# A change to a kernel

A Trainium2 kernel in Tile for eight cores. Each change is traced through the code before it is run; then its result is given, and at the end why.

## The inputs

From the reference program:

~~~python
kernel_name = 'mk_seq_preln_d1_jaxref_r4_d279df'
_drawn_inputs = setup_float32
def setup_float32(seed: int=0):
    np.random.seed(seed)
    _w = jnp.asarray
    def _L0_attn_setup():
        import jax, jax.numpy as jnp
        import numpy as np
        N_HEADS = 16
        def _rope_tables(C, d_head):
            i = jnp.arange(d_head // 2, dtype=jnp.float32)
            theta = jnp.power(10000.0, -2.0 * (i - 1.0) / d_head)
            ang = jnp.arange(C, dtype=jnp.float32)[:, None] * theta[None, :]
            return (jnp.cos(ang), jnp.sin(ang))
        def _rotate(t, cos, sin):
            te, to = (t[..., 0::2], t[..., 1::2])
            re = te * cos - to * sin
            ro = te * sin + to * cos
            return jnp.stack([re, ro], axis=-1).reshape(t.shape)
        key = jax.random.key(0)
        k1, k2, k3 = jax.random.split(key, 3)
        B, C, D = (2, 512, 256)
        x = jax.random.normal(k1, (B, C, D), dtype=jnp.float32)
        Wqkv = jax.random.normal(k2, (D, 3 * D), dtype=jnp.float32) * 0.02
        Wout = jax.random.normal(k3, (D, D), dtype=jnp.float32) * 0.02
        bout = jnp.zeros((D,), dtype=jnp.float32)
        return {'x': x, 'Wqkv': Wqkv, 'Wout': Wout, 'bout': bout}
    _L0_attn_in = _L0_attn_setup()
    def _L0_ffn_setup():
        import jax, jax.numpy as jnp
        import numpy as np
        D_MODEL = 256
        EXPERT_DIM = 128
        N_EXPERTS = 8
        TOP_K = 2
        def _sq_relu(h):
            return jnp.square(jax.nn.relu(h))
        key = jax.random.key(0)
        ks = jax.random.split(key, 6)
        s = 0.02
        x = jax.random.normal(ks[0], (2, 512, D_MODEL), dtype=jnp.float32)
        Ws1 = jax.random.normal(ks[1], (D_MODEL, EXPERT_DIM), dtype=jnp.float32) * s
        Ws2 = jax.random.normal(ks[2], (EXPERT_DIM, D_MODEL), dtype=jnp.float32) * s
        W1 = jax.random.normal(ks[3], (N_EXPERTS, D_MODEL, EXPERT_DIM), dtype=jnp.float32) * s
        W2 = jax.random.normal(ks[4], (N_EXPERTS, EXPERT_DIM, D_MODEL), dtype=jnp.float32) * s
        Wr = jax.random.normal(ks[5], (D_MODEL, N_EXPERTS), dtype=jnp.float32) * s
        return {'x': x, 'Ws1': Ws1, 'Ws2': Ws2, 'W1': W1, 'W2': W2, 'Wr': Wr}
    _L0_ffn_in = _L0_ffn_setup()
    _d = {'L0_attn_x': _L0_attn_in['x'], 'L0_attn_Wqkv': _L0_attn_in['Wqkv'], 'L0_attn_Wout': _L0_attn_in['Wout'], 'L0_attn_bout': _L0_attn_in['bout'], 'L0_ffn_Ws1': _L0_ffn_in['Ws1'], 'L0_ffn_Ws2': _L0_ffn_in['Ws2'], 'L0_ffn_W1': _L0_ffn_in['W1'], 'L0_ffn_W2': _L0_ffn_in['W2'], 'L0_ffn_Wr': _L0_ffn_in['Wr']}
    _x0 = _d['L0_attn_x']
    _d['L0_attn_x'] = jax.random.normal(jax.random.fold_in(jax.random.key(0), 1), (8, 1024, 256), dtype=_x0.dtype)
    del _x0
    return _d
def setup_float32(seed=0):
    import zlib
    import numpy as np
    out = dict(_drawn_inputs(seed))
    spreads = {'L0_attn_bout': (0.0, 0.1)}
    factors = {}
    for name, (base, spread) in spreads.items():
        noise = np.random.default_rng([zlib.crc32(name.encode()), seed]).standard_normal(out[name].shape)
        drawn = base * np.exp(spread * noise) if base else spread * noise
        out[name] = jnp.asarray(drawn.astype(out[name].dtype))
    for name, factor in factors.items():
        out[name] = (out[name] * factor).astype(out[name].dtype)
    return out
def setup_inputs():
    return {k: jnp.asarray(v).astype(jnp.bfloat16) for k, v in setup_float32(0).items()}
~~~

## The kernel

This version passes the check below. Lines that stand in the diff are not repeated here, as marked.

~~~python
# ... lines 1 to 13 stand in the diff
    return {"L0_attn_x": (CORES, None, None)}
def _tables():
    i = np.arange(DH // 2, dtype=np.float32)
    theta = np.power(np.float32(10000.0), np.float32(-2.0) * (i - np.float32(1.0)) / np.float32(DH)).astype(np.float32)
    ang = (np.arange(C, dtype=np.float32)[:, None] * theta[None, :]).astype(np.float32)
    cos, sin = np.cos(ang.astype(np.float64)), np.sin(ang.astype(np.float64))
    cs = np.zeros((32, C), np.float32)
    for d in range(DH):
        cs[d] = cos[:, d // 2]
# ... lines 23 to 68 stand in the diff
        tc.tile_pool(name="exps", bufs=4) as ep,
        tc.tile_pool(name="work", bufs=2) as wp,
# ... lines 71 to 382 stand in the diff
~~~

## The check

Each version is built for the chip and then run in the instruction-level simulator with its race detector on. The run must end, and the outputs must be finite and agree with the reference within bounds. A version can fail by a data race, a semaphore race, a deadlock, NaN or inf, wrong values, a read of memory that it has not written, or a refusal by the build. The simulator fills memory that was never written with NaN and refuses most reads of bytes that still belong to an earlier tile. Tile gives a tile its slot at its first write; tiles of one tag take their slots in the order in which the code first writes them, while other ready work may be reordered; a deadlock over slots is found when the kernel is built.

## Change 1, to the kernel above

~~~diff
--- before.py
+++ after.py
@@ -1,13 +1,16 @@
+import ml_dtypes
 import numpy as np
 from concourse import mybir, bass
 import concourse.tile as tile
 AF = mybir.ActivationFunctionType
 ALU = mybir.AluOpType
+ET = mybir.EngineType
 F32 = mybir.dt.float32
 BF = mybir.dt.bfloat16
 C, D, H, DH, E, F = 1024, 256, 16, 16, 8, 128
 CORES = ("core_a", "core_b", "hbm")
-CHUNKS = [(0, 4), (4, 3), (7, 1)]
+CHUNKS = [(0, 2), (2, 2), (4, 2), (6, 1), (7, 1)]
+STREAM = [(0, 0), (1, 0), (0, 1), (1, 1), (0, 2), (1, 2), (0, 3), (1, 3)] + [(c, g) for c in (2, 3, 4) for g in range(4)]
 BIG = 1.0e30
 EPS = 1e-5
 def input_shard_spec():
@@ -23,46 +26,50 @@
         cs[16 + d] = (-1.0 if d % 2 == 0 else 1.0) * sin[:, d // 2]
     cs = np.tile(cs, (4, 1))
     ident = np.eye(128, dtype=np.float32)
+    perm = np.zeros((128, 128), np.float32)
+    for b in range(4):
+        for j in range(16):
+            perm[32 * b + j, 32 * b + j] = 1.0
+            perm[32 * b + (j ^ 1), 32 * b + 16 + j] = 1.0
     r = np.arange(128)
     dup = ((r[:, None] // 32 == r[None, :] // 32) & (r[:, None] % 16 == r[None, :] % 16)).astype(np.float32)
     sel = np.zeros((128, 8, 128), np.float32)
     for e in range(8):
-        sel[e, e, :] = BIG
-    return np.concatenate([ident, dup, cs, sel.reshape(128, -1)], axis=1)
-def _head_banks(q0, nq):
-    den = [("d", kt, qt) for kt in range(8) for qt in range(q0, q0 + nq)]
-    num = [("n", kt, qt) for kt in range(q0 + nq) for qt in range(max(q0, kt), q0 + nq)]
-    blocks = den + num
-    odd = len(blocks) % 4
-    half = [blocks[:odd]] if odd else []
-    rest = blocks[odd:]
-    return half, [rest[i:i + 4] for i in range(0, len(rest), 4)]
-def _group_tiles(q0, nq):
-    half, full = _head_banks(q0, nq)
-    nxt = [0] * 4
-    def take(r):
-        b = (r, full[nxt[r]])
-        nxt[r] += 1
-        return b
-    tiles = []
-    if half:
-        h = half[0]
-        tiles.append([take(0), take(1), (2, h)])
-        tiles.append([take(3), take(0), (1, h)])
-        tiles.append([take(2), take(3), (0, h)])
-        tiles.append([take(1), take(2), (3, h)])
-    rest = []
-    r = 0
-    while any(nxt[k] < len(full) for k in range(4)):
-        if nxt[r] < len(full):
-            rest.append(take(r))
-        r = (r + 1) % 4
-    tiles += [rest[i:i + 3] for i in range(0, len(rest), 3)]
+        sel[e, e, :] = -BIG
+    bf = ml_dtypes.bfloat16
+    small = np.concatenate([ident, perm, dup], axis=1).astype(bf)
+    return small, cs.astype(bf), sel.reshape(128, -1)[:8].astype(bf)
+def _group_tiles(q0, nq, plain_first=False):
+    segs = [("d", kt, q0, nq) for kt in range(8)]
+    segs += [("n", kt, max(q0, kt), q0 + nq - max(q0, kt)) for kt in range(q0 + nq)]
+    banks, cur, used = [], [], 0
+    for s in segs:
+        if used + s[3] > 4:
+            banks.append((cur, used))
+            cur, used = [], 0
+        cur.append(s + (used * 128,))
+        used += s[3]
+    banks.append((cur, used))
+    full = [(r, b, u) for b, u in banks if u == 4 for r in range(4)]
+    rag = [(r, b, u) for b, u in banks if u < 4 for r in range(4)]
+    assert len(rag) in (0, 4)
+    if not rag:
+        return [full[i:i + 3] for i in range(0, len(full), 3)]
+    if plain_first:
+        assert len(full) == 16
+        return [full[i:i + 3] for i in range(0, 15, 3)] + [[full[15], rag[0]], rag[1:]]
+    front, back = full[:-8], full[-8:]
+    tiles = [front[i:i + 3] for i in range(0, len(front), 3)]
+    for i, r in enumerate((2, 0, 3, 1)):
+        tiles.append([back[2 * i], back[2 * i + 1], rag[r]])
     return tiles
 def kernel(tc, ins, outs):
     nc = tc.nc
     out = outs[0]
-    tab_d = nc.inline_tensor(_tables(), name="tables") if False else nc.inline_tensor(_tables())
+    small_n, cs_n, sel_n = _tables()
+    small_d = nc.inline_tensor(small_n)
+    cs_d = nc.inline_tensor(cs_n)
+    sel_d = nc.inline_tensor(sel_n)
     x_d = ins["L0_attn_x"]
     with (
         tc.tile_pool(name="const", bufs=1) as cp,
@@ -71,312 +78,349 @@
         tc.tile_pool(name="sc", bufs=2, space=bass.MemoryType.PSUM) as scp,
         tc.tile_pool(name="yb", bufs=1, space=bass.MemoryType.PSUM) as ybp,
         tc.tile_pool(name="ms", bufs=1, space=bass.MemoryType.PSUM) as msp,
+        tc.manual_schedule(engines={ET.PE, ET.Activation}),
     ):
         x_sb = cp.tile([128, 8, D], BF, name="x_sb")
         xv = x_d[0].rearrange("(t p) d -> p t d", p=128)
-        for t in range(8):
-            (nc.sync if t % 2 == 0 else nc.scalar).dma_start(out=x_sb[:, t, :], in_=xv[:, t, :])
         wqkv = cp.tile([128, 2, 3 * D], BF, name="wqkv")
-        nc.sync.dma_start(out=wqkv[:], in_=ins["L0_attn_Wqkv"][:, :].rearrange("(k p) n -> p k n", p=128))
-        tab = cp.tile([128, 128 + 128 + C + 8 * 128], BF, name="tab")
-        nc.gpsimd.dma_start(out=tab[:], in_=tab_d[:, :])
-        ident, dup = tab[:, 0:128], tab[:, 128:256]
-        cs = tab[:, 256:256 + C]
-        sel = tab[:, 256 + C:].rearrange("p (e f) -> p e f", e=8)
-        wout = cp.tile([128, 2, D], BF, name="wout")
+        wv = ins["L0_attn_Wqkv"][:, :].rearrange("(k p) n -> p k n", p=128)
+        small = cp.tile([128, 384], BF, name="small")
+        cs = cp.tile([128, C], BF, name="cs")
+        nc.sync.dma_start(out=x_sb[:, 0:2, :], in_=xv[:, 0:2, :])
+        nc.scalar.dma_start(out=wqkv[:], in_=wv)
+        nc.gpsimd.dma_start(out=small[:], in_=small_d[:, :])
+        for t in range(1, 4):
+            nc.sync.dma_start(out=x_sb[:, 2 * t:2 * t + 2, :], in_=xv[:, 2 * t:2 * t + 2, :])
+        nc.sync.dma_start(out=cs[:], in_=cs_d[:, :])
+        ident, perm, dup = small[:, 0:128], small[:, 128:256], small[:, 256:384]
+        eps = cp.tile([128, 8], F32, name="eps")
+        nc.vector.memset(eps[:], EPS)
+        mhalf = cp.tile([128, 8], F32, name="mhalf")
+        nc.vector.memset(mhalf[:], -0.5)
+        warm = cp.tile([128, 8], F32, name="warm")
+        nc.scalar.activation(warm[:], eps[:], AF.Exp)
+        ones = cp.tile([128, 128], BF, name="ones")
+        nc.vector.memset(ones[:], 1.0)
+        def rstd_of(mv, n):
+            ve = wp.tile([128, 8], F32, name="ve")
+            nc.vector.tensor_scalar(ve[:, :n], mv[:, :n, 1], EPS, None, op0=ALU.add)
+            rs = wp.tile([128, 8], F32, name="rs")
+            nc.gpsimd.tensor_tensor(rs[:, :n], ve[:, :n], mhalf[:, :n], op=ALU.pow)
+            return rs
+        def norm(src, n):
+            st = wp.tile([128, 2, 6], F32, name="st")
+            mv = wp.tile([128, 2, 2], F32, name="mv")
+            for j in range(n):
+                nc.vector.bn_stats(st[:, j, :], src[:, j, :])
+                nc.vector.bn_aggr(mv[:, j, :], st[:, j, :])
+            rs = rstd_of(mv, n)
+            xn = wp.tile([128, 2, D], BF, name="xn")
+            for j in range(n):
+                nc.vector.tensor_scalar(xn[:, j, :], src[:, j, :], mv[:, j, 0:1], rs[:, j:j + 1], op0=ALU.subtract, op1=ALU.mult)
+            return xn
+        raw = cp.tile([128, 4, 2, C], BF, name="raw")
+        qp = cp.tile([128, 4, C], BF, name="qp")
+        kp = cp.tile([128, 4, C], BF, name="kp")
+        kd = cp.tile([128, 4, C], BF, name="kd")
+        v = cp.tile([128, 8, H, 32], BF, name="v")
+        xnT = cp.tile([128, 2, C], BF, name="xnT")
+        kraw, qraw = raw[:, :, 1, :], raw[:, :, 0, :]
+        def misc():
+            return msp.tile([128, 512], F32, name="mst", tag="ms")
+        def proj_mm(g, s, c0, n, ps):
+            for k in range(2):
+                for r in range(4):
+                    h = 4 * g + r
+                    nc.tensor.matmul(ps[32 * r:32 * r + 32, :n], wqkv[:, k, s * D + h * 16:s * D + h * 16 + 32], xnT[:, k, c0:c0 + n], start=k == 0, stop=k == 1)
+        def proj(g, s, hf):
+            ps = misc()
+            proj_mm(g, s, hf * 512, 512, ps)
+            nc.vector.tensor_copy(raw[:, g, s, hf * 512:(hf + 1) * 512], ps[:])
+        def permute(g, s, hf):
+            sl = slice(hf * 512, (hf + 1) * 512)
+            ps = misc()
+            nc.tensor.matmul(ps[:], perm, raw[:, g, s, sl], start=True, stop=True)
+            nc.vector.tensor_tensor((qp, kp)[s][:, g, sl], ps[:], cs[:, sl], op=ALU.mult)
+        def kdup(g, hf):
+            sl = slice(hf * 512, (hf + 1) * 512)
+            ps = misc()
+            nc.tensor.matmul(ps[:], dup, kp[:, g, sl], start=True, stop=True)
+            nc.vector.tensor_copy(kd[:, g, sl], ps[:])
+        def vproj(t2):
+            ps = misc()
+            for j in range(2):
+                t = t2 * 2 + j
+                for k in range(2):
+                    nc.tensor.matmul(ps[:, j * 256:(j + 1) * 256], xnT[:, k, t * 128:(t + 1) * 128], wqkv[:, k, 2 * D:], start=k == 0, stop=k == 1)
+            nc.vector.tensor_copy(v[:, t2 * 2:t2 * 2 + 2, :, 0:16], ps[:].rearrange("p (t h d) -> p t h d", t=2, h=H))
+        first = scp.tile([128, 3, 512], F32, name="sct", tag="sc")
+        def quarter(t):
+            xn = norm(x_sb[:, 2 * t:2 * t + 2, :], 2)
+            tp = misc()
+            tp = tp[:].bitcast(BF).rearrange("p (k t) -> p k t", k=4)
+            for j in range(2):
+                for k in range(2):
+                    nc.tensor.transpose(tp[:, k, j * 128:(j + 1) * 128], xn[:, j, k * 128:(k + 1) * 128], ident)
+            nc.vector.tensor_copy(xnT[:, :, t * 256:(t + 1) * 256], tp[:, 0:2, :])
+            if t == 0:
+                proj_mm(0, 1, 0, 256, first[:, 0, :])
+                proj_mm(0, 0, 0, 256, first[:, 1, :])
+                nc.vector.tensor_copy(raw[:, 0, 1, 0:256], first[:, 0, 0:256])
+                nc.scalar.copy(raw[:, 0, 0, 0:256], first[:, 1, 0:256])
+            else:
+                ps = misc() if t == 3 else ybp.tile([128, 512], F32, name="ybt", tag="yb")
+                proj_mm(0, 1, t * 256, 256, ps)
+                nc.vector.tensor_copy(raw[:, 0, 1, t * 256:(t + 1) * 256], ps[:, 0:256])
+        def proj_q1():
+            ps = misc()
+            proj_mm(0, 0, 256, 256, ps)
+            nc.vector.tensor_copy(raw[:, 0, 0, 256:512], ps[:, 0:256])
+        quarter(0)
+        wout = cp.tile([128, 4, D], BF, name="wout")
         bout = cp.tile([1, D], BF, name="bout")
         w1 = cp.tile([128, 9, 2, F], BF, name="w1")
         w2 = cp.tile([128, 9, D], BF, name="w2")
         wr = cp.tile([128, 2, E], BF, name="wr")
-        zero = cp.tile([128, 512], BF, name="zero")
-        nc.vector.memset(zero[:], 0.0)
-        ones = cp.tile([128, 128], BF, name="ones")
-        nc.vector.memset(ones[:], 1.0)
-        eps = cp.tile([128, 8], F32, name="eps")
-        nc.vector.memset(eps[:], EPS)
-        mhalf = cp.tile([128, 8], F32, name="mhalf")
-        nc.vector.memset(mhalf[:], -0.5)
-        wqk = cp.tile([128, 2, 2, H, 32], BF, name="wqk")
-        for s in range(2):
-            for k in range(2):
-                src = wqkv[:, k, s * D:(s + 1) * D].rearrange("p (h i two) -> p h i two", h=H, two=2)
-                dst = wqk[:, s, k].rearrange("p h (b i two) -> p h b i two", b=2, two=2)
-                eng = nc.gpsimd
-                eng.tensor_copy(dst[:, :, 0].rearrange("p h i two -> p h (i two)"), src.rearrange("p h i two -> p h (i two)"))
-                eng.tensor_copy(dst[:, :, 1, :, 0], src[:, :, :, 1])
-                eng.tensor_copy(dst[:, :, 1, :, 1], src[:, :, :, 0])
-        def rstd_of(mv, n):
-            ve = wp.tile([128, 8], F32, name="ve")
-            nc.gpsimd.tensor_tensor(ve[:, :n], mv[:, :n, 1], eps[:, :n], op=ALU.add)
-            rs = wp.tile([128, 8], F32, name="rs")
-            nc.gpsimd.tensor_tensor(rs[:, :n], ve[:, :n], mhalf[:, :n], op=ALU.pow)
-            return rs
-        xnT = cp.tile([128, 2, C], BF, name="xnT")
-        trp = [scp.tile([128, 3, 512], F32, name="sct", tag="sc") for _ in range(1)][0]
-        for hf in range(2):
-            st = wp.tile([128, 4, 6], F32, name="st")
-            mv = wp.tile([128, 4, 2], F32, name="mv")
-            for j in range(4):
-                nc.vector.bn_stats(st[:, j, :], x_sb[:, hf * 4 + j, :])
-                nc.vector.bn_aggr(mv[:, j, :], st[:, j, :])
-            rs = rstd_of(mv, 4)
-            xn = wp.tile([128, 4, D], BF, name="xn")
-            tpb = trp[:, hf, :].bitcast(BF).rearrange("p (k t) -> p k t", k=2)
-            for j in range(4):
-                nc.vector.tensor_scalar(xn[:, j, :], x_sb[:, hf * 4 + j, :], mv[:, j, 0:1], rs[:, j:j + 1], op0=ALU.subtract, op1=ALU.mult)
-                for k in range(2):
-                    nc.tensor.transpose(tpb[:, k, j * 128:(j + 1) * 128], xn[:, j, k * 128:(k + 1) * 128], ident)
-            nc.vector.tensor_copy(xnT[:, 0, hf * 512:(hf + 1) * 512], tpb[:, 0])
-            nc.scalar.copy(xnT[:, 1, hf * 512:(hf + 1) * 512], tpb[:, 1])
-        qraw = cp.tile([128, 4, C], BF, name="qraw")
-        kraw = cp.tile([128, 4, C], BF, name="kraw")
-        qp = cp.tile([128, 4, C], BF, name="qp")
-        kp = cp.tile([128, 4, C], BF, name="kp")
-        kd = cp.tile([128, 4, C], BF, name="kd")
-        v = cp.tile([128, 8, D], BF, name="v")
-        def proj(g, s, hf, ps):
-            dst = (qraw, kraw)[s]
-            sl = slice(hf * 512, (hf + 1) * 512)
-            for k in range(2):
-                nc.tensor.matmul(ps, wqk[:, s, k, 4 * g:4 * g + 4, :].rearrange("p h c -> p (h c)"), xnT[:, k, sl], start=k == 0, stop=k == 1)
-            nc.vector.tensor_copy(dst[:, g, sl], ps)
-        def rope(g, s, hf):
-            sl = slice(hf * 512, (hf + 1) * 512)
-            raw, prod = (qraw, qp) if s == 0 else (kraw, kp)
-            nc.vector.tensor_tensor(prod[:, g, sl], raw[:, g, sl], cs[:, sl], op=ALU.mult)
-        def kdup(g, hf, ps):
-            sl = slice(hf * 512, (hf + 1) * 512)
-            nc.tensor.matmul(ps, dup, kp[:, g, sl], start=True, stop=True)
-            nc.vector.tensor_copy(kd[:, g, sl], ps)
-        def vproj(t2, ps):
-            for j in range(2):
-                t = t2 * 2 + j
-                for k in range(2):
-                    nc.tensor.matmul(ps[:, j * 256:(j + 1) * 256], xnT[:, k, t * 128:(t + 1) * 128], wqkv[:, k, 2 * D:], start=k == 0, stop=k == 1)
-            nc.vector.tensor_copy(v[:, t2 * 2:t2 * 2 + 2, :].rearrange("p t d -> p (t d)"), ps)
-        pj = scp.tile([128, 3, 512], F32, name="sct", tag="sc")
-        proj(0, 1, 0, pj[:, 0, :])
-        proj(0, 0, 0, pj[:, 1, :])
-        proj(0, 1, 1, pj[:, 2, :])
-        def misc():
-            return msp.tile([128, 512], F32, name="mst", tag="ms")
+        sel = cp.tile([8, 8, F], BF, name="sel")
         def late_loads():
-            nc.sync.dma_start(out=wout[:], in_=ins["L0_attn_Wout"][:, :].rearrange("(k p) n -> p k n", p=128))
+            nc.gpsimd.memset(v[:, :, :, 16:32], 0.0)
+            nc.gpsimd.memset(wout[:], 0.0)
+            for r in range(4):
+                nc.sync.dma_start(out=wout[32 * r:32 * r + 16, :, :], in_=ins["L0_attn_Wout"][:, :].rearrange("(g q p) n -> q p g n", g=4, q=4)[r])
             nc.sync.dma_start(out=bout[:], in_=ins["L0_attn_bout"][:].rearrange("(a n) -> a n", a=1))
+            nc.sync.dma_start(out=wr[:], in_=ins["L0_ffn_Wr"][:, :].rearrange("(k p) e -> p k e", p=128))
+            nc.sync.dma_start(out=sel[:], in_=sel_d[:, :].rearrange("p (e f) -> p e f", e=8))
             nc.sync.dma_start(out=w1[:, 0], in_=ins["L0_ffn_Ws1"][:, :].rearrange("(k p) f -> p k f", p=128))
             for e in range(8):
                 nc.sync.dma_start(out=w1[:, 1 + e], in_=ins["L0_ffn_W1"][e].rearrange("(k p) f -> p k f", p=128))
             nc.sync.dma_start(out=w2[:, 0], in_=ins["L0_ffn_Ws2"][:, :])
             nc.sync.dma_start(out=w2[:, 1:], in_=ins["L0_ffn_W2"][:, :, :].rearrange("e p d -> p e d"))
-            nc.sync.dma_start(out=wr[:], in_=ins["L0_ffn_Wr"][:, :].rearrange("(k p) e -> p k e", p=128))
-        jobs = []
-        jobs += [lambda hf=hf: (rope(0, 1, hf), kdup(0, hf, misc())) for hf in range(2)]
-        jobs += [lambda: rope(0, 0, 0)]
-        jobs += [lambda t2=t2: vproj(t2, misc()) for t2 in range(4)]
+        jobs = [lambda t=t: quarter(t) for t in range(1, 4)]
+        jobs += [late_loads]
+        jobs += [proj_q1, lambda: permute(0, 1, 0), lambda: permute(0, 0, 0), lambda: kdup(0, 0)]
+        jobs += [lambda t2=t2: vproj(t2) for t2 in range(2)]
         for g in range(1, 4):
-            jobs += [lambda g=g, hf=hf: proj(g, 1, hf, misc()) for hf in range(2)]
-            jobs += [lambda g=g: proj(g, 0, 0, misc())]
-            jobs += [lambda g=g, hf=hf: (rope(g, 1, hf), kdup(g, hf, misc())) for hf in range(2)]
-            jobs += [lambda g=g: rope(g, 0, 0)]
+            jobs += [lambda g=g, s=s, hf=hf: proj(g, s, hf) for s, hf in ((1, 0), (0, 0), (1, 1))]
+            jobs += [lambda g=g: permute(g, 1, 0), lambda g=g: permute(g, 0, 0), lambda g=g: kdup(g, 0)]
         for g in range(4):
-            jobs += [lambda g=g: (proj(g, 0, 1, misc()), rope(g, 0, 1))]
-        late_loads()
-        y = cp.tile([128, 8, D], BF, name="y")
-        def scores(g, blocks_tile):
+            jobs += [lambda g=g: permute(g, 1, 1), lambda g=g: proj(g, 0, 1), lambda g=g: kdup(g, 1), lambda g=g: permute(g, 0, 1)]
+        jobs += [lambda t2=t2: vproj(t2) for t2 in range(2, 4)]
+        yn = cp.tile([128, 4, C], BF, name="yn")
+        def scores(g, tile_banks):
             sc = scp.tile([128, 3, 512], F32, name="sct", tag="sc")
-            runs = []
-            for b, (r, blocks) in enumerate(blocks_tile):
-                col = 0
-                i = 0
-                rr = []
-                while i < len(blocks):
-                    kind, kt, qt = blocks[i]
-                    j = i
-                    while j + 1 < len(blocks) and blocks[j + 1] == (kind, kt, blocks[j][2] + 1):
-                        j += 1
-                    n = j - i + 1
-                    rr.append((b, r, kind, kt, qt, n, i * 128))
-                    i = j + 1
-                runs.append(rr)
-            order = []
-            for i in range(max(len(rr) for rr in runs)):
-                order += [rr[i] for rr in runs if i < len(rr)]
-            for b, r, kind, kt, qt, n, c0 in order:
-                nr = 16 if kind == "d" else 32
-                ks, qs = (kraw, qraw) if kind == "d" else (kd, qp)
-                p = slice(32 * r, 32 * r + nr)
-                nc.tensor.matmul(sc[:, b, c0:c0 + n * 128], ks[p, g, kt * 128:(kt + 1) * 128], qs[p, g, qt * 128:(qt + n) * 128], start=True, stop=True)
-            ncol = (len(blocks_tile) - 1) * 512 + len(blocks_tile[-1][1]) * 128
+            for i in range(4):
+                for b, (r, segs, used) in enumerate(tile_banks):
+                    if i >= len(segs):
+                        continue
+                    kind, kt, qt, n, c0 = segs[i]
+                    if kind == "d":
+                        ks, qs, p = kraw, qraw, slice(32 * r, 32 * r + 16)
+                    else:
+                        ks, qs, p = kd, qp, slice(32 * r, 32 * r + 32)
+                    nc.tensor.matmul(sc[:, b, c0:c0 + n * 128], ks[p, g, kt * 128:(kt + 1) * 128], qs[p, g, qt * 128:(qt + n) * 128], start=True, stop=True)
+            nb, ncol = len(tile_banks), tile_banks[-1][2] * 128
             et = ep.tile([128, 3 * 512], BF, name="et", tag="et")
-            nc.scalar.activation(et[:, :ncol], sc[:].rearrange("p a b -> p (a b)")[:, :ncol], AF.Exp, scale=0.25)
-            for b, (r, blocks) in enumerate(blocks_tile):
-                for i, (kind, kt, qt) in enumerate(blocks):
+            if all(u == tile_banks[-1][2] for _, _, u in tile_banks):
+                nc.scalar.activation(et[:].rearrange("p (a b) -> p a b", a=3)[:, :nb, :ncol], sc[:, :nb, :ncol], AF.Exp, scale=0.25)
+            else:
+                ncol += (nb - 1) * 512
+                nc.scalar.activation(et[:, :ncol], sc[:].rearrange("p a b -> p (a b)")[:, :ncol], AF.Exp, scale=0.25)
+            for b, (r, segs, used) in enumerate(tile_banks):
+                for kind, kt, qt, n, c0 in segs:
                     if kind == "n" and kt == qt:
-                        a = et[:, b * 512 + i * 128:b * 512 + (i + 1) * 128]
+                        a = et[:, b * 512 + c0:b * 512 + c0 + 128]
                         nc.gpsimd.affine_select(out=a, in_=a, pattern=[[1, 128]], compare_op=ALU.is_ge, fill=0.0, base=0, channel_multiplier=-1)
             return et
-        def accumulate(g, q0, nq, blocks_tile, et, yb, last):
-            n_all = sum(len(bl) for _, bl in blocks_tile)
-            i_all = 0
-            for b, (r, blocks) in enumerate(blocks_tile):
-                for i, (kind, kt, qt) in enumerate(blocks):
-                    i_all += 1
-                    lhs = et[:, b * 512 + i * 128:b * 512 + (i + 1) * 128]
-                    ql = qt - q0
-                    if kind == "d":
-                        o = yb[:, 256 + ql * 4 + r:256 + ql * 4 + r + 1]
-                        rhs = ones[:, 0:1]
-                    else:
-                        o = yb[:, ql * 64 + r * 16:ql * 64 + r * 16 + 16]
-                        h = 4 * g + r
-                        rhs = v[:, kt, h * 16:(h + 1) * 16]
-                    nc.tensor.matmul(o, lhs, rhs, start=False, stop=last and i_all == n_all, skip_group_check=True)
-        def finish(g, q0, nq, yb):
-            rec = wp.tile([128, 16], F32, name="rec")
-            nc.vector.reciprocal(rec[:, :nq * 4], yb[:, 256:256 + nq * 4])
-            o = y[:, q0:q0 + nq, g * 64:(g + 1) * 64].rearrange("p t (h d) -> p t h d", h=4)
-            a = yb[:, :nq * 64].rearrange("p (t h d) -> p t h d", t=nq, h=4)
-            bb = rec[:, :nq * 4].rearrange("p (t h) -> p t h", h=4).unsqueeze(3).broadcast_to([128, nq, 4, 16])
-            for t in range(nq):
-                nc.vector.tensor_tensor(o[:, t], a[:, t], bb[:, t], op=ALU.mult)
-        every = {}
-        def post(q0, nq, tail):
+        seen = set()
+        def accumulate(c, g, tile_banks, et, yb, last):
+            q0, nq = CHUNKS[c]
+            todo = []
+            for i in range(4):
+                for b, (r, segs, used) in enumerate(tile_banks):
+                    if i < len(segs):
+                        todo.append((b, r) + segs[i])
+            for m, (b, r, kind, kt, qt, n, c0) in enumerate(todo):
+                rhs = et[:, b * 512 + c0:b * 512 + c0 + n * 128]
+                o0 = (qt - q0) * 128 + (nq * 128 if kind == "d" else 0)
+                lhs = ones[:, 0:32] if kind == "d" else v[:, kt, 4 * g + r, :]
+                st = (c, g, r) not in seen
+                seen.add((c, g, r))
+                nc.tensor.matmul(yb[32 * r:32 * r + 32, o0:o0 + n * 128], lhs, rhs, start=st, stop=last and m == len(todo) - 1, skip_group_check=True)
+        def finish(c, g, yb):
+            q0, nq = CHUNKS[c]
+            n = nq * 128
+            rec = wp.tile([128, 256], F32, name="rec")
+            nc.vector.reciprocal(rec[:, :n], yb[:, n:2 * n])
+            nc.vector.tensor_tensor(yn[:, g, q0 * 128:q0 * 128 + n], yb[:, 0:n], rec[:, :n], op=ALU.mult)
+        def post(c):
+            q0, nq = CHUNKS[c]
+            tail = c == len(CHUNKS) - 1
             S = {}
             n = nq * 128
-            def bank():
-                if tail:
-                    return scp.tile([128, 3, 512], F32, name="sct", tag="sc")[:, 0, :]
-                return misc()
-            def transpose_all(src, dst):
-                for k in range(2):
-                    ps = bank().bitcast(BF)
-                    for j in range(nq):
-                        nc.tensor.transpose(ps[:, j * 128:(j + 1) * 128], src[:, j, k * 128:(k + 1) * 128], ident)
-                    nc.vector.tensor_copy(dst[:, k, :n], ps[:, :n])
-            def j_yT():
-                S["yT"] = wp.tile([128, 2, 512], BF, name="yT")
-                transpose_all(y[:, q0:q0 + nq, :], S["yT"])
-            def j_wout(j0):
-                if j0 == 0:
-                    S["x1"] = wp.tile([128, 4, D], F32, name="x1")
-                ps = bank()
-                m = min(2, nq - j0)
-                for j in range(m):
+            def j_wout():
+                S["x1"] = wp.tile([128, 2, D], F32, name="x1")
+                ps = misc()
+                for j in range(nq):
                     o = ps[:, j * 256:(j + 1) * 256]
+                    nc.tensor.matmul(o, ones[0:1, :], bout[:, :], start=True, stop=False)
+                    for g in range(4):
+                        nc.tensor.matmul(o, yn[:, g, (q0 + j) * 128:(q0 + j + 1) * 128], wout[:, g, :], start=False, stop=g == 3)
+                nc.vector.tensor_tensor(S["x1"][:, :nq, :].rearrange("p t d -> p (t d)"), ps[:, :nq * 256], x_sb[:, q0:q0 + nq, :].rearrange("p t d -> p (t d)"), op=ALU.add)
+                S["xn"] = norm(S["x1"], nq)
+            def j_xT():
+                S["xT"] = wp.tile([128, 2, 256], BF, name="xT")
+                ps = misc()[:].bitcast(BF).rearrange("p (k t) -> p k t", k=4)
+                for j in range(nq):
                     for k in range(2):
-                        nc.tensor.matmul(o, S["yT"][:, k, (j0 + j) * 128:(j0 + j + 1) * 128], wout[:, k, :], start=k == 0, stop=False)
-                    nc.tensor.matmul(o, ones[0:1, :], bout[:, :], start=False, stop=True)
-                nc.vector.tensor_tensor(S["x1"][:, j0:j0 + m, :].rearrange("p t d -> p (t d)"), ps[:, :m * 256], x_sb[:, q0 + j0:q0 + j0 + m, :].rearrange("p t d -> p (t d)"), op=ALU.add)
-            def j_ln():
-                st = wp.tile([128, 4, 6], F32, name="st")
-                mv = wp.tile([128, 4, 2], F32, name="mv")
-                for j in range(nq):
-                    nc.vector.bn_stats(st[:, j, :], S["x1"][:, j, :])
-                    nc.vector.bn_aggr(mv[:, j, :], st[:, j, :])
-                rs = rstd_of(mv, nq)
-                xn = wp.tile([128, 4, D], BF, name="xn")
-                for j in range(nq):
-                    nc.vector.tensor_scalar(xn[:, j, :], S["x1"][:, j, :], mv[:, j, 0:1], rs[:, j:j + 1], op0=ALU.subtract, op1=ALU.mult)
-                S["xn"] = xn
-            def j_xT():
-                S["xT"] = wp.tile([128, 2, 512], BF, name="xT")
-                transpose_all(S["xn"], S["xT"])
+                        nc.tensor.transpose(ps[:, k, j * 128:(j + 1) * 128], S["xn"][:, j, k * 128:(k + 1) * 128], ident)
+                nc.vector.tensor_copy(S["xT"][:, :, :n], ps[:, 0:2, :n])
             def j_route():
-                ps = bank()
+                ps = misc()
                 for j in range(nq):
                     for k in range(2):
                         nc.tensor.matmul(ps[:, j * 8:(j + 1) * 8], S["xT"][:, k, j * 128:(j + 1) * 128], wr[:, k, :], start=k == 0, stop=k == 1)
-                lg = wp.tile([128, 4, 8], F32, name="lg")
+                lg = wp.tile([128, 2, 8], F32, name="lg")
                 nc.vector.tensor_copy(lg[:, :nq, :].rearrange("p a b -> p (a b)"), ps[:, :nq * 8])
-                mx = wp.tile([128, 4, 8], F32, name="mx")
+                mx = wp.tile([128, 2, 8], F32, name="mx")
+                dd = wp.tile([128, 2], F32, name="dd")
+                ee = wp.tile([128, 2], F32, name="ee")
+                np1 = wp.tile([128, 2], F32, name="np1")
+                nm = wp.tile([128, 2, 8], BF, name="nm")
                 for j in range(nq):
                     nc.vector.max(mx[:, j, :], lg[:, j, :])
-                d = wp.tile([128, 4], F32, name="dd")
-                nc.vector.tensor_tensor(d[:, :nq], mx[:, :nq, 1], mx[:, :nq, 0], op=ALU.subtract)
-                e = wp.tile([128, 4], F32, name="ee")
-                nc.scalar.activation(e[:, :nq], d[:, :nq], AF.Exp)
-                nc.vector.tensor_scalar(e[:, :nq], e[:, :nq], 1.0, None, op0=ALU.add)
-                rw = wp.tile([128, 4], F32, name="rw")
-                nc.vector.reciprocal(rw[:, :nq], e[:, :nq])
-                p1 = wp.tile([128, 4], F32, name="p1")
-                nc.vector.tensor_scalar(p1[:, :nq], rw[:, :nq], 1.0, None, op0=ALU.is_ge)
-                mk = wp.tile([128, 4, 8], F32, name="mk")
-                mkb = wp.tile([128, 4, 8], BF, name="mkb")
-                for j in range(nq):
-                    nc.vector.tensor_scalar(mk[:, j, :], lg[:, j, :], mx[:, j, 0:1], p1[:, j:j + 1], op0=ALU.is_equal, op1=ALU.mult)
-                nc.vector.tensor_scalar(mkb[:, :nq, :].rearrange("p a b -> p (a b)"), mk[:, :nq, :].rearrange("p a b -> p (a b)"), -1.0, None, op0=ALU.add)
-                S["mkb"] = mkb
+                nc.vector.tensor_tensor(dd[:, :nq], mx[:, :nq, 1], mx[:, :nq, 0], op=ALU.subtract)
+                nc.scalar.activation(ee[:, :nq], dd[:, :nq], AF.Exp)
+                nc.vector.tensor_scalar(np1[:, :nq], ee[:, :nq], 1.0, 1.0, op0=ALU.add, op1=ALU.is_gt)
+                for j in range(nq):
+                    nc.vector.tensor_scalar(nm[:, j, :], lg[:, j, :], mx[:, j, 0:1], np1[:, j:j + 1], op0=ALU.is_lt, op1=ALU.max)
+                S["nm"] = nm
             def j_mask():
-                ps = bank().bitcast(BF)
-                for j in range(nq):
-                    nc.tensor.transpose(ps[0:8, j * 128:(j + 1) * 128], S["mkb"][:, j, :], ident)
-                S["mT"] = wp.tile([8, 512], BF, name="mT")
+                ps = misc()[:].bitcast(BF)
+                for j in range(nq):
+                    nc.tensor.transpose(ps[0:8, j * 128:(j + 1) * 128], S["nm"][:, j, :], ident)
+                S["mT"] = wp.tile([8, 256], BF, name="mT")
                 nc.vector.tensor_copy(S["mT"][:, :n], ps[0:8, :n])
-            def j_up(e):
-                if e == 0:
-                    S["h"] = wp.tile([128, 9, 512], BF, name="h")
-                ps = bank()
-                for k in range(2):
-                    nc.tensor.matmul(ps[:, :n], w1[:, e, k, :], S["xT"][:, k, :n], start=k == 0, stop=(k == 1 and e == 0))
-                if e:
-                    nc.tensor.matmul(ps[:, :n], sel[0:8, e - 1, :], S["mT"][:, :n], start=False, stop=True)
+            def j_up(e0):
+                if e0 == 0:
+                    S["h"] = wp.tile([128, 9, 256], BF, name="h")
+                ps = misc()
+                ne = min(2, 9 - e0)
+                for i in range(ne):
+                    e = e0 + i
+                    o = ps[:, i * n:(i + 1) * n]
+                    for k in range(2):
+                        nc.tensor.matmul(o, w1[:, e, k, :], S["xT"][:, k, :n], start=k == 0, stop=(k == 1 and e == 0))
+                    if e:
+                        nc.tensor.matmul(o, sel[:, e - 1, :], S["mT"][:, :n], start=False, stop=True)
                 r = wp.tile([128, 512], BF, name="r")
-                nc.vector.tensor_scalar(r[:, :n], ps[:, :n], 0.0, None, op0=ALU.max)
-                if tail:
-                    nc.scalar.activation(S["h"][:, e, :n], r[:, :n], AF.Square)
-                else:
-                    nc.gpsimd.tensor_tensor(S["h"][:, e, :n], r[:, :n], r[:, :n], op=ALU.mult)
-            def j_down(j0):
-                if j0 == 0:
+                nc.vector.tensor_scalar(r[:, :ne * n], ps[:, :ne * n], 0.0, None, op0=ALU.max)
+                rv = r[:, :ne * n].rearrange("p (e t) -> p e t", e=ne)
+                nc.gpsimd.tensor_tensor(S["h"][:, e0:e0 + ne, :n], rv, rv, op=ALU.mult)
+            def j_down(j):
+                if j == 0:
                     S["o"] = cp.tile([128, nq, D], BF, name=f"o{q0}")
-                ps = bank()
-                m = min(2, nq - j0)
-                for j in range(m):
-                    o = ps[:, j * 256:(j + 1) * 256]
-                    for e in range(9):
-                        nc.tensor.matmul(o, S["h"][:, e, (j0 + j) * 128:(j0 + j + 1) * 128], w2[:, e, :], start=e == 0, stop=e == 8)
-                nc.vector.tensor_tensor(S["o"][:, j0:j0 + m, :].rearrange("p t d -> p (t d)"), ps[:, :m * 256], S["x1"][:, j0:j0 + m, :].rearrange("p t d -> p (t d)"), op=ALU.add)
+                ps = misc()
+                for e in range(9):
+                    nc.tensor.matmul(ps[:, 0:256], S["h"][:, e, j * 128:(j + 1) * 128], w2[:, e, :], start=e == 0, stop=e == 8)
+                nc.vector.tensor_tensor(S["o"][:, j, :], ps[:, 0:256], S["x1"][:, j, :], op=ALU.add)
             def j_send():
                 ev = cp.tile([128, 8, nq, D], BF, name=f"ev{q0}")
                 with tc.collective(replica_groups=[list(range(8))], shared_outs=[ev[:]], sems=1) as cc:
                     (recv,) = cc.sems
                     inc = cc.remote_dma_broadcast_einops(ev[:].rearrange("p r t d -> p r (t d)"), S["o"][:].rearrange("p t d -> p (t d)"), remote_sem=recv, repeat="R p f -> S p R f")
                     cc.wait_inc(recv, inc, acquire=[ev[:]])
-                for r in range(8):
-                    nc.sync.dma_start(out=out[r].rearrange("(t p) d -> p t d", p=128)[:, q0:q0 + nq, :], in_=ev[:, r])
-            js = [j_yT]
-            js += [lambda j0=j0: j_wout(j0) for j0 in range(0, nq, 2)]
-            js += [j_ln, j_xT, j_route, j_mask]
-            js += [lambda e=e: j_up(e) for e in range(9)]
-            js += [lambda j0=j0: j_down(j0) for j0 in range(0, nq, 2)]
+                ov = out.rearrange("r (t p) d -> p r t d", p=128)
+                for j in range(nq):
+                    if tail:
+                        nc.sync.dma_start(out=ov[:, 0:4, q0 + j, :], in_=ev[:, 0:4, j, :])
+                        nc.scalar.dma_start(out=ov[:, 4:8, q0 + j, :], in_=ev[:, 4:8, j, :])
+                    else:
+                        nc.sync.dma_start(out=ov[:, :, q0 + j, :], in_=ev[:, :, j, :])
+            def j_tail_wout_a():
+                S["x1"] = wp.tile([128, 2, D], F32, name="x1")
+                S["ps"] = misc()
+                nc.tensor.matmul(S["ps"][:, 0:256], ones[0:1, :], bout[:, :], start=True, stop=False)
+                for g in range(3):
+                    nc.tensor.matmul(S["ps"][:, 0:256], yn[:, g, q0 * 128:(q0 + 1) * 128], wout[:, g, :], start=False, stop=False)
+            def j_tail():
+                ps = S["ps"]
+                nc.tensor.matmul(ps[:, 0:256], yn[:, 3, q0 * 128:(q0 + 1) * 128], wout[:, 3, :], start=False, stop=True)
+                nc.vector.tensor_tensor(S["x1"][:, 0, :], ps[:, :256], x_sb[:, q0, :], op=ALU.add)
+                S["xn"] = norm(S["x1"], 1)
+                j_xT()
+                hp = scp.tile([128, 3, 512], F32, name="sct", tag="sc")
+                S["h"] = wp.tile([128, 9, 256], BF, name="h")
+                lp = msp.tile([128, 512], F32, name="mst", tag="ms")
+                xT = S["xT"]
+                for k in range(2):
+                    nc.tensor.matmul(lp[:, 0:8], xT[:, k, 0:128], wr[:, k, :], start=k == 0, stop=k == 1)
+                mx = wp.tile([128, 2, 8], F32, name="mx")
+                ee = wp.tile([128, 2], F32, name="ee")
+                np1 = wp.tile([128, 2], F32, name="np1")
+                nm = wp.tile([128, 2, 8], BF, name="nm")
+                nc.vector.max(mx[:, 0, :], lp[:, 0:8])
+                nc.scalar.activation(ee[:, 0:1], mx[:, 0, 0:1], AF.Exp, bias=mx[:, 0, 1:2], scale=-1.0)
+                nc.vector.tensor_scalar(np1[:, 0:1], ee[:, 0:1], 1.0, 1.0, op0=ALU.add, op1=ALU.is_gt)
+                nc.vector.tensor_scalar(nm[:, 0, :], lp[:, 0:8], mx[:, 0, 0:1], np1[:, 0:1], op0=ALU.is_lt, op1=ALU.max)
+                for e in range(9):
+                    o = hp[:, e // 4, (e % 4) * 128:(e % 4 + 1) * 128]
+                    for k in range(2):
+                        nc.tensor.matmul(o, w1[:, e, k, :], xT[:, k, :128], start=k == 0 and e % 4 == 0, stop=False, skip_group_check=True)
+                mpt = ybp.tile([128, 512], F32, name="ybt", tag="yb")
+                mp = mpt[:].bitcast(BF)
+                nc.tensor.transpose(mp[0:8, 0:128], nm[:, 0, :], ident)
+                mT = wp.tile([8, 256], BF, name="mT")
+                nc.vector.tensor_copy(mT[:, :128], mp[0:8, :128])
+                for e in range(1, 9):
+                    o = hp[:, e // 4, (e % 4) * 128:(e % 4 + 1) * 128]
+                    nc.tensor.matmul(o, sel[:, e - 1, :], mT[:, :128], start=False, stop=True, skip_group_check=True)
+                h = S["h"]
+                for b, eng in ((0, "a"), (1, "v"), (2, "a")):
+                    ne = min(4, 9 - 4 * b)
+                    r = wp.tile([128, 512], BF, name="r")
+                    if eng == "a":
+                        nc.scalar.activation(r[:, :ne * 128], hp[:, b, :ne * 128], AF.Relu)
+                    else:
+                        nc.vector.tensor_scalar(r[:, :ne * 128], hp[:, b, :ne * 128], 0.0, None, op0=ALU.max)
+                    rv = r[:, :ne * 128].rearrange("p (e t) -> p e t", e=ne)
+                    nc.vector.tensor_tensor(h[:, 4 * b:4 * b + ne, :128], rv, rv, op=ALU.mult)
+                j_down(0)
+                j_send()
+            if tail:
+                return j_tail_wout_a, j_tail
+            js = [j_wout, j_xT, j_route, j_mask]
+            js += [lambda e=e: j_up(e) for e in range(0, 9, 2)]
+            js += [lambda j=j: j_down(j) for j in range(nq)]
             js += [j_send]
             return js
         stream = []
-        for ci, (q0, nq) in enumerate(CHUNKS):
-            for g in range(4):
-                ts = _group_tiles(q0, nq)
-                for i, t in enumerate(ts):
-                    stream.append((ci, g, q0, nq, t, i == 0, i == len(ts) - 1))
+        for c, g in STREAM:
+            ts = _group_tiles(*CHUNKS[c], plain_first=(c, g) == (0, 0))
+            for i, t in enumerate(ts):
+                stream.append((c, g, t, i == 0, i == len(ts) - 1))
         ybs = {}
-        pend = None
-        def drain(p):
-            ci, g, q0, nq, t, first, last, et = p
-            if first:
-                yb = ybp.tile([128, 512], F32, name="ybt", tag="yb")
-                ybs[ci, g] = yb
-                nc.tensor.matmul(yb[:, 0:272], zero[:, 0:128], zero[:, 0:272], start=True, stop=False, skip_group_check=True)
-            accumulate(g, q0, nq, t, et, ybs[ci, g], last)
+        LAST = len(CHUNKS) - 1
+        tail_jobs = post(LAST)
+        pend = []
+        def drain():
+            c, g, t, fst, last, et = pend.pop(0)
+            if fst:
+                ybs[c, g] = ybp.tile([128, 512], F32, name="ybt", tag="yb")
+            accumulate(c, g, t, et, ybs[c, g], last)
             if last:
-                finish(g, q0, nq, ybs[ci, g])
-                if g == 3:
-                    jobs.extend(post(q0, nq, ci == len(CHUNKS) - 1))
-        for n, (ci, g, q0, nq, t, first, last) in enumerate(stream):
-            et = scores(g, t)
-            if pend is not None:
-                drain(pend)
-            pend = (ci, g, q0, nq, t, first, last, et)
+                finish(c, g, ybs[c, g])
+                if c == LAST and g == 2:
+                    jobs.append(tail_jobs[0])
+                elif g == 3 and c < LAST:
+                    jobs.extend(post(c))
+        for n, (c, g, t, fst, last) in enumerate(stream):
+            pend.append((c, g, t, fst, last, scores(g, t)))
+            if len(pend) > 2:
+                drain()
             if jobs:
                 jobs.pop(0)()
-        drain(pend)
         while jobs:
             jobs.pop(0)()
+        while pend:
+            drain()
+        tail_jobs[1]()
~~~

### Trace

1. Hunks in diff order.
- Header: `CHUNKS` becomes five chunks, `STREAM` orders (chunk, group) pairs, `ET` and `ml_dtypes` are imported.
- Tables: `perm` added, `sel` holds -BIG, tables split into `small`, `cs`, `sel`.
- `_group_tiles`: segments packed into 4-block banks, with a `plain_first` ordering.
- `kernel` head: three inline tensors, `manual_schedule` for PE and Activation, new loads.
- Projections: `raw`, `permute`, `kdup`, `vproj` through the one `ms` bank; `quarter` uses `ms`, `yb` and `first` from `sc`.
- `late_loads` and the `jobs` list, one job per stream step.
- `scores`, `accumulate`, `finish`: `yb` is now transposed, with quadrants 32r.
- `post`: pairs of experts per bank, inverted mask, split tail.
- Driver: `pend` of depth two, tail jobs at the end.

2. Projection. `wqkv[:, k, s * D + h * 16:s * D + h * 16 + 32]` takes 32 columns: head h and the next 16 columns. For s=1, h=15 this is columns 496 to 527 of 768, in bounds. Rows 32r+16 to 32r+31 of `raw` hold another head, finite. Does that leak? `perm` uses only rows 32b+j and 32b+(j^1) with j below 16, and "d" scores slice 16 rows. The output quadrant's 16 upper rows become the pair-swapped values, matching `cs[16 + d]`.

3. Accumulation. Is one start per quadrant enough? `st = (c, g, r) not in seen` starts once per (chunk, group, r), writing `yb[32 * r:32 * r + 32, ...]`. The Trainium skill's PSUM page says the first matmul clears bits over the bank on the written quadrants only, and later columns with clear bits overwrite. So four quadrants stay independent, and the columns reach at most 512. Zero columns `v[:, :, :, 16:32]` give finite zero rows.

4. Mask. `np1` is (1+e) > 1, and `nm` is max(lg < mx, np1), times -BIG. The old form kept an expert when 1/(1+e) >= 1 and lg equals mx. The two are equivalent.

5. Tail banks. `hp` starts only at e%4==0, k==0; each of three banks is cleared once over 128 partitions and the other columns overwrite first. Can `S["ps"]` block `ms`? It is taken by `tail_jobs[0]`, appended after (4,2) finishes; posts of chunks 0 to 3 were queued earlier, so it is the last `ms` job. (4,3) has 16 full entries, six tiles, so (4,2) drains inside the loop. `j_tail` then ends that tile before `j_xT` takes the slot.

6. `yb` slots early on. At n=0 and n=1 the jobs `quarter(1)` and `quarter(2)` take `yb`; the first `drain()` is at n=2, and `quarter(3)` uses `misc()`. No hold blocks the accumulator.

7. Tile order of (0,0). Chunk 0 is (0,2). Segments: eight "d" of width 2, then "n" kt=0 width 2 and kt=1 width 1. Banks: four full ("d" kt pairs 0-1, 2-3, 4-5, 6-7) and one ragged with 3 blocks of "n". `full` has 16 entries, `rag` 4. With `plain_first`: five tiles from `range(0, 15, 3)`, then `[full[15], rag[0]]`, then `rag[1:]`. Stream indices are 0 to 4, 5, and 6.

8. Jobs against that order. The loop does `scores(g, t)`, perhaps `drain()`, then one `jobs.pop(0)()`. The list is quarter 1, 2, 3, `late_loads`, `proj_q1`, `permute(0, 1, 0)`, `permute(0, 0, 0)`, `kdup(0, 0)`, `vproj(0)`, `vproj(1)`. So n=0 pops quarter 1, n=1 quarter 2, n=2 quarter 3, n=3 the loads, n=4 `proj_q1`, n=5 permute of K, n=6 permute of Q, n=7 `kdup`, n=8 `vproj(0)`.

9. "d" reads. n=0 reads K tokens 0-255, written by `quarter(0)`. n=1 reaches kt 2-3, written after n=0. n=2 reaches kt 4-5 in its third entry, written after n=1. n=4 reaches kt 6-7, written by `quarter(3)` after n=2. Each is written before its read.

10. "n" reads at n=5. Who wrote `kd` and `qp` before `scores(0, [full[15], rag[0]])`? That tile's second entry takes `ks, qs, p = kd, qp, slice(...)` and reads `kd[0:32, 0, 0:128]` and `qp[0:32, 0, 0:256]`. The only writer of `kd` is `nc.vector.tensor_copy(kd[:, g, sl], ps[:])` in `kdup`, first called after n=7. The only writer of that part of `qp` is `permute(0, 0, 0)`, after n=6. Five jobs ran before n=5, and none is of these. Nothing is called outside the list except `quarter(0)`, which writes only `xnT` and `raw`.

11. Could the scheduler mend it? Dependencies follow traced order, so a read traced before the write cannot wait for it; it orders the write after the read. PE is moreover under `manual_schedule`, and `kdup`'s own matmul is later on PE. `rag[1:]` at n=6 has the same fault.

12. A second instance. At n=7 `drain()` accumulates tile 5 with `v[:, 0, 0, :]`; columns 0:16 come from `vproj(0)`, popped at n=8. Also unwritten.

13. Later groups. (1,0) occupies n=7 to 14; its first "n" segment comes in its sixth or later tile, n≥12, after `kdup(0, 0)`. (0,1) starts at n=15 and meets rag at n=18; g=1's `kdup` pops at n=15. These are in time, so the fault belongs to the `plain_first` group.

14. Weighing. The read of `kd` and `qp` at n=5 is certain on every schedule and precedes the `v` read. The simulator fills such bytes with NaN and reports the read; a build that objects to a tile read before its first write, or NaN being reported, are the lesser alternatives. The forecast is a read of never-written memory.

Verdict before the run: it reads memory that it has not written, or goes out of bounds (chance of passing: 4 in 100).

### Result

The version read memory that it had not written, or went out of bounds.

~~~text
concourse.bass_interp.WorkerFailure: Worker process crashed during simulation: 1 (exit code 1), 2 (exit code 1), 3 (exit code 1), 4 (exit code 1), 5 (exit code 1), 6 (exit code 1), 7 (exit code 1), 8 (exit code 1)
Worker 1 raised RuntimeError: Attempt to read data for sbuf tensor kd_139 (id: 17) accessed memory that's uninitialized
(The other workers' errors are in this exception's `raised`, and on stderr.)
~~~

## Trying a fix

Steps 8, 10 and 11 found this fault: `kd_139`, read uninitialized by worker 1, is the `kd` that tile 5 reads before `kdup(0, 0)`. A repair must trace `qp` and `kd` by n=4, and `vproj(0)` by n=6 for step 12. Merging jobs keeps `plain_first` intact.

~~~diff
--- before.py
+++ after.py
@@ -197,6 +197,6 @@
             nc.sync.dma_start(out=w2[:, 1:], in_=ins["L0_ffn_W2"][:, :, :].rearrange("e p d -> p e d"))
         jobs = [lambda t=t: quarter(t) for t in range(1, 4)]
-        jobs += [late_loads]
-        jobs += [proj_q1, lambda: permute(0, 1, 0), lambda: permute(0, 0, 0), lambda: kdup(0, 0)]
+        jobs += [lambda: (late_loads(), proj_q1())]
+        jobs += [lambda: (permute(0, 1, 0), permute(0, 0, 0), kdup(0, 0))]
         jobs += [lambda t2=t2: vproj(t2) for t2 in range(2)]
         for g in range(1, 4):
~~~

The loads and `proj_q1` now run at n=3, both permutes and `kdup(0, 0)` at n=4, and `vproj(0)` at n=5, before its first use in the drain at n=7. Every later setup job moves three steps earlier, so its deadline still holds. The one `ms` bank is still taken and released in sequence. The remaining risk is a hidden race or a value error in the rewritten attention or tail, most of which the run never reached. Chance of passing: 80 in 100.

The patched version passed the check.

The run confirms the patch in the simulator (the patched version was not run on a chip). It cures the fault: the writes of `qp`, `kd` and `v` are now traced before their reads, and no wait or memset was added. It gives up the spreading of five jobs over five turns, which now share two, and keeps `plain_first` and the chunks. No run tested the merge of `late_loads` and `proj_q1` apart from the other. No other printed place needs the same mend.

## Why change 1 failed

The deciding rule comes from the code and the message: a read is ordered only after writes traced before it, and the simulator refuses a plain matmul's read of unwritten bytes. Before the change, the first "n" blocks of the first group came in its eleventh tile, n=10, long after the jobs of n=0 to 2 had filled both operands. On a chip the early matmuls would use whatever SBUF held, giving wrong scores (not run).

The trace in hindsight. The forecast was right, and by the real cause: steps 7, 8 and 10 decided it. Two side statements are false. Step 13 says of (1,0) "its first "n" segment comes in its sixth or later tile, n≥12"; with 20 full and 4 ragged entries, `front` gives four tiles and the fifth, n=11, already carries `rag[2]`. `kdup(0, 0)` at n=7 still precedes it. Step 10 says `quarter(0)` "writes only `xnT` and `raw`"; it also writes `first`, its `ms` tile and the `norm` scratch, though neither `kd` nor `qp`. The second fault, step 12's `v` read at n=7, is absent from the patched version, which runs `vproj(0)` at n=5; no run showed it alone. The message settles step 14's doubt about how the unwritten read would show.

To carry over. When work is handed out one job per loop turn, number the turns and check that each buffer's producing job is traced before the first read of that buffer. In this loop the job pops last in its turn, so it must pop on an earlier turn than that read: `scores` reads `kd` and `qp` on the tile's own turn, and the drain reads `v` two turns later. Check this especially in the first group, where a new kind of segment can come up while its producers are still queued. Here `plain_first` already puts the ragged entries last, at n=5 and n=6, where the other order would start them at n=3, and that was still too early for this job list.
